# Run-time segment addressing in the path products and sums, and pacing of the indirect row gathers

A Trainium2 kernel in raw Bass, reviewed for correctness before it was run.

## The reference

~~~python
import numpy as np
import jax
import jax.numpy as jnp
def _softmax(x, axis=-1):
    return jax.nn.softmax(x, axis=axis)
def _gelu(x):
    return jax.nn.gelu(x, approximate=True)
def _silu(x):
    return jax.nn.silu(x)
def _sigmoid(x):
    return jax.nn.sigmoid(x)
def _layernorm(x, axis=-1, eps=1e-05):
    m = jnp.mean(x, axis=axis, keepdims=True)
    v = jnp.var(x, axis=axis, keepdims=True)
    return (x - m) / jnp.sqrt(v + eps)
def _scatter_add(tgt, idx, src, axis=0):
    return tgt.at[idx].add(src)
def _segment_sum(src, seg, n):
    return jax.ops.segment_sum(src, seg, n)
kernel_name = 'mk_gnn_ffn_d2_gnn_r32_cc86c4'
def setup_inputs(seed: int=0):
    np.random.seed(seed)
    _w = jnp.asarray
    def _rec_inputs():
        import jax
        import jax.numpy as jnp
        _gk = jax.random.key(seed)
        x = -0.0002928 + 1 * jax.random.normal(jax.random.fold_in(_gk, 1), (256, 512), jnp.float32)
        _s = jax.random.randint(jax.random.fold_in(_gk, 2), (2048,), 0, 256, jnp.int32)
        _d = jax.random.randint(jax.random.fold_in(_gk, 3), (2048,), 0, 256, jnp.int32)
        _loop = jnp.arange(256, dtype=jnp.int32)
        src = jnp.concatenate([_s, _d, _loop])
        dst = jnp.concatenate([_d, _s, _loop])
        _o = jnp.argsort(dst, stable=True)
        src = src[_o]
        dst = dst[_o]
        edge_attr_512 = -8.16379e-05 + 0.999858 * jax.random.normal(jax.random.fold_in(_gk, 12), (4352, 512), jnp.float32)
        return (x, src, dst, edge_attr_512)
    x, src, dst, edge_attr_512 = _rec_inputs()
    def _L0_gnn_setup():
        import jax, jax.numpy as jnp
        import numpy as np
        N = 256
        D = 512
        E = 8192
        STEPS = 3
        key = jax.random.key(seed)
        k1, k2, k3 = jax.random.split(key, 3)
        x = jax.random.normal(k1, (N, D), dtype=jnp.float32)
        edge_index = jax.random.randint(k2, (2, E), 0, N, dtype=jnp.int32)
        W = jax.random.normal(k3, (D, D), dtype=jnp.float32) / np.sqrt(D)
        b = jnp.zeros((D,), dtype=jnp.float32)
        diffusion_weights = jnp.ones((STEPS + 1,), dtype=jnp.float32) / (STEPS + 1)
        return {'x': x, 'edge_index': edge_index, 'W': W, 'b': b, 'diffusion_weights': diffusion_weights}
    _L0_gnn_all = _L0_gnn_setup()
    _L0_gnn_in = {k: v for k, v in _L0_gnn_all.items() if k in ('W', 'b', 'diffusion_weights')}
    del _L0_gnn_all
    def _L0_ffn_setup():
        import jax, jax.numpy as jnp
        import numpy as np
        G = 4
        EPG = 4
        E = 16
        KG = 2
        K = 2
        GTP = 0.9
        TP = 0.9
        SCALE = 1.0 / float(np.sqrt(G))
        def _routing_weights(xf, Wr, br, Wgate, bgate):
            N = xf.shape[0]
            gp = jax.nn.softmax(xf @ Wr + br, axis=-1)
            order = jnp.argsort(-gp, axis=-1)
            sp_k = jnp.take_along_axis(gp, order, axis=-1)[:, :KG]
            idx_k = order[:, :KG]
            act = jnp.cumsum(sp_k, axis=-1) <= GTP
            act = act.at[:, 0].set(True)
            mp = sp_k * act
            rn = mp / (jnp.sum(mp, axis=-1, keepdims=True) + 1e-09)
            w_group = jnp.zeros((N, G), xf.dtype).at[jnp.arange(N)[:, None], idx_k].set(rn)
            ep = jax.nn.softmax(jnp.einsum('nd,gde->nge', xf, Wgate) + bgate, axis=-1)
            eorder = jnp.argsort(-ep, axis=-1)
            esp = jnp.take_along_axis(ep, eorder, axis=-1)[:, :, :K]
            eidx = eorder[:, :, :K]
            eact = jnp.cumsum(esp, axis=-1) <= TP
            eact = eact.at[:, :, 0].set(True)
            emp = esp * eact
            ern = emp / (jnp.sum(emp, axis=-1, keepdims=True) + 1e-09)
            w_exp = jnp.zeros((N, G, EPG), xf.dtype).at[jnp.arange(N)[:, None, None], jnp.arange(G)[None, :, None], eidx].set(ern)
            return (w_group[:, :, None] * w_exp * SCALE).reshape(N, E)
        key = jax.random.key(seed)
        ks = jax.random.split(key, 6)
        B, T, D, H = (2, 1024, 512, 64)
        x = jax.random.normal(ks[0], (B, T, D), jnp.float32)
        Wr = jax.random.normal(ks[1], (D, G), jnp.float32) * 0.02
        br = jnp.zeros((G,), jnp.float32)
        Wgate = jax.random.normal(ks[2], (G, D, EPG), jnp.float32) * 0.02
        bgate = jnp.zeros((G, EPG), jnp.float32)
        W1 = jax.random.normal(ks[3], (E, D, H), jnp.float32) * 0.02
        W3 = jax.random.normal(ks[4], (E, D, H), jnp.float32) * 0.02
        W2 = jax.random.normal(ks[5], (E, H, D), jnp.float32) * 0.02
        return {'x': x, 'Wr': Wr, 'br': br, 'Wgate': Wgate, 'bgate': bgate, 'W1': W1, 'W3': W3, 'W2': W2}
    _L0_ffn_all = _L0_ffn_setup()
    _L0_ffn_in = {k: v for k, v in _L0_ffn_all.items() if k in ('Wr', 'br', 'Wgate', 'bgate', 'W1', 'W3', 'W2')}
    del _L0_ffn_all
    def _L1_gnn_setup():
        import jax, jax.numpy as jnp
        import numpy as np
        N_NODES = 625
        N_EDGES = 6250
        N_SEG = 16
        EXTENT = 32
        N_PATHS = 64
        OP_SIZE = N_SEG * EXTENT
        key = jax.random.key(seed)
        k1, k2, k3, k4, k5, k6 = jax.random.split(key, 6)
        x_nodes = jax.random.normal(k1, (N_NODES, OP_SIZE), dtype=jnp.float32)
        x_edges = jax.random.normal(k2, (N_EDGES, OP_SIZE), dtype=jnp.float32)
        path_coeffs = jax.random.normal(k3, (N_PATHS,), dtype=jnp.float32)
        src = jax.random.randint(k4, (N_EDGES,), 0, N_NODES, dtype=jnp.int64)
        dst = jax.random.randint(k5, (N_EDGES,), 0, N_NODES, dtype=jnp.int64)
        path_indices = jax.random.randint(k6, (N_PATHS, 3), 0, N_SEG, dtype=jnp.int64)
        return {'x_nodes': x_nodes, 'x_edges': x_edges, 'path_coeffs': path_coeffs, 'src': src, 'dst': dst, 'path_indices': path_indices}
    _L1_gnn_all = _L1_gnn_setup()
    _L1_gnn_in = {k: v for k, v in _L1_gnn_all.items() if k in ('path_coeffs', 'path_indices')}
    del _L1_gnn_all
    def _L1_ffn_setup():
        import jax, jax.numpy as jnp
        import numpy as np
        NEXPERTS = 16
        key = jax.random.key(seed)
        k1, k2, k3, k4 = jax.random.split(key, 4)
        B, S, D = (4, 64, 512)
        E, Sets, F = (16, 4, 32)
        scale = 0.02
        return {'x': jax.random.normal(k1, (B, S, D), dtype=jnp.float32), 'controller': jax.random.normal(k2, (D, E, Sets), dtype=jnp.float32) * scale, 'f1': jax.random.normal(k3, (D, E, Sets, F), dtype=jnp.float32) * scale, 'f2': jax.random.normal(k4, (E, Sets, F, D), dtype=jnp.float32) * scale}
    _L1_ffn_all = _L1_ffn_setup()
    _L1_ffn_in = {k: v for k, v in _L1_ffn_all.items() if k in ('controller', 'f1', 'f2')}
    del _L1_ffn_all
    return {'x': x, 'src': src, 'dst': dst, 'edge_attr_512': edge_attr_512, 'L0_gnn_W': _L0_gnn_in['W'], 'L0_gnn_b': _L0_gnn_in['b'], 'L0_gnn_diffusion_weights': _L0_gnn_in['diffusion_weights'], 'L0_ffn_Wr': _L0_ffn_in['Wr'], 'L0_ffn_br': _L0_ffn_in['br'], 'L0_ffn_Wgate': _L0_ffn_in['Wgate'], 'L0_ffn_bgate': _L0_ffn_in['bgate'], 'L0_ffn_W1': _L0_ffn_in['W1'], 'L0_ffn_W3': _L0_ffn_in['W3'], 'L0_ffn_W2': _L0_ffn_in['W2'], 'L1_gnn_path_coeffs': _L1_gnn_in['path_coeffs'], 'L1_gnn_path_indices': _L1_gnn_in['path_indices'], 'L1_ffn_controller': _L1_ffn_in['controller'], 'L1_ffn_f1': _L1_ffn_in['f1'], 'L1_ffn_f2': _L1_ffn_in['f2']}
def reference(x, src, dst, edge_attr_512, L0_gnn_W, L0_gnn_b, L0_gnn_diffusion_weights, L0_ffn_Wr, L0_ffn_br, L0_ffn_Wgate, L0_ffn_bgate, L0_ffn_W1, L0_ffn_W3, L0_ffn_W2, L1_gnn_path_coeffs, L1_gnn_path_indices, L1_ffn_controller, L1_ffn_f1, L1_ffn_f2):
    import jax
    import jax.numpy as jnp
    def _L0_gnn_ref(x, edge_index, W, b, diffusion_weights):
        import jax, jax.numpy as jnp
        import numpy as np
        N = 256
        D = 512
        E = 8192
        STEPS = 3
        h = x @ W + b
        row, col = (edge_index[0], edge_index[1])
        adj = jnp.zeros((N, N), dtype=h.dtype)
        adj = adj.at[row, col].set(1.0)
        adj = adj.at[col, row].set(1.0)
        adj = adj + jnp.eye(N, dtype=h.dtype)
        row_sum = adj.sum(axis=1, keepdims=True)
        adj = adj / jnp.maximum(row_sum, 1.0)
        out = diffusion_weights[0] * h
        cur = h
        for i in range(STEPS):
            cur = adj @ cur
            out = out + diffusion_weights[i + 1] * cur
        return jax.nn.relu(out)
    def _L0_ffn_ref(x, Wr, br, Wgate, bgate, W1, W3, W2):
        import jax, jax.numpy as jnp
        import numpy as np
        G = 4
        EPG = 4
        E = 16
        KG = 2
        K = 2
        GTP = 0.9
        TP = 0.9
        SCALE = 1.0 / float(np.sqrt(G))
        def _routing_weights(xf, Wr, br, Wgate, bgate):
            N = xf.shape[0]
            gp = jax.nn.softmax(xf @ Wr + br, axis=-1)
            order = jnp.argsort(-gp, axis=-1)
            sp_k = jnp.take_along_axis(gp, order, axis=-1)[:, :KG]
            idx_k = order[:, :KG]
            act = jnp.cumsum(sp_k, axis=-1) <= GTP
            act = act.at[:, 0].set(True)
            mp = sp_k * act
            rn = mp / (jnp.sum(mp, axis=-1, keepdims=True) + 1e-09)
            w_group = jnp.zeros((N, G), xf.dtype).at[jnp.arange(N)[:, None], idx_k].set(rn)
            ep = jax.nn.softmax(jnp.einsum('nd,gde->nge', xf, Wgate) + bgate, axis=-1)
            eorder = jnp.argsort(-ep, axis=-1)
            esp = jnp.take_along_axis(ep, eorder, axis=-1)[:, :, :K]
            eidx = eorder[:, :, :K]
            eact = jnp.cumsum(esp, axis=-1) <= TP
            eact = eact.at[:, :, 0].set(True)
            emp = esp * eact
            ern = emp / (jnp.sum(emp, axis=-1, keepdims=True) + 1e-09)
            w_exp = jnp.zeros((N, G, EPG), xf.dtype).at[jnp.arange(N)[:, None, None], jnp.arange(G)[None, :, None], eidx].set(ern)
            return (w_group[:, :, None] * w_exp * SCALE).reshape(N, E)
        B, T, D = x.shape
        xf = x.reshape(-1, D)
        tw = _routing_weights(xf, Wr, br, Wgate, bgate)
        out = jnp.zeros_like(xf)
        for e in range(E):
            h = jax.nn.silu(xf @ W1[e]) * (xf @ W3[e])
            out = out + tw[:, e:e + 1] * (h @ W2[e])
        return out.reshape(B, T, D)
    def _L1_gnn_ref(x_nodes, x_edges, path_coeffs, src, dst, path_indices):
        import jax, jax.numpy as jnp
        import numpy as np
        N_NODES = 625
        N_EDGES = 6250
        N_SEG = 16
        EXTENT = 32
        N_PATHS = 64
        OP_SIZE = N_SEG * EXTENT
        n_nodes = x_nodes.shape[0]
        x1 = x_nodes[src].reshape(-1, N_SEG, EXTENT)
        x2 = x_edges.reshape(-1, N_SEG, EXTENT)
        i1, i2, i3 = (path_indices[:, 0], path_indices[:, 1], path_indices[:, 2])
        contrib = path_coeffs[None, :, None] * x1[:, i1, :] * x2[:, i2, :]
        edge_out = jnp.zeros((x2.shape[0], N_SEG, EXTENT), x_nodes.dtype).at[:, i3, :].add(contrib)
        out = jnp.zeros((n_nodes, OP_SIZE), x_nodes.dtype).at[dst].add(edge_out.reshape(-1, OP_SIZE))
        return out
    def _L1_ffn_ref(x, controller, f1, f2):
        import jax, jax.numpy as jnp
        import numpy as np
        NEXPERTS = 16
        B, S, D = x.shape
        t = NEXPERTS
        grouped = x.reshape(B, S // t, t, D)
        cont_logits = jnp.einsum('bgtd,des->bgtes', grouped, controller)
        tie = jnp.linspace(0.0, 1e-06, t, dtype=x.dtype).reshape(t, 1, 1)
        cont_logits = cont_logits + tie
        cont_perm = (cont_logits == jnp.max(cont_logits, axis=-3, keepdims=True)).astype(x.dtype)
        intermediate = jnp.einsum('bgtd,desf->bgtesf', grouped, f1)
        inner = jnp.einsum('bgtesf,bgtes->bgesf', intermediate, cont_perm)
        inner = jax.nn.relu(inner)
        inter2 = jnp.einsum('bgesf,esfd->bgesd', inner, f2)
        result = jnp.einsum('bgesd,bgtes->bgtd', inter2, cont_perm)
        return result.reshape(B, S, D)
    edge_index = jnp.stack([src, dst])
    x = x + _L0_gnn_ref(_layernorm(x, axis=-1), edge_index, L0_gnn_W, L0_gnn_b, L0_gnn_diffusion_weights)
    x = x + _L0_ffn_ref(_layernorm(x, axis=-1)[None], L0_ffn_Wr, L0_ffn_br, L0_ffn_Wgate, L0_ffn_bgate, L0_ffn_W1, L0_ffn_W3, L0_ffn_W2)[0]
    x = x + _L1_gnn_ref(_layernorm(x, axis=-1), edge_attr_512, L1_gnn_path_coeffs, src, dst, L1_gnn_path_indices)
    x = x + _L1_ffn_ref(_layernorm(x, axis=-1)[None], L1_ffn_controller, L1_ffn_f1, L1_ffn_f2)[0]
    return x
_drawn_inputs = setup_inputs
def setup_inputs(seed=0):
    import zlib
    import numpy as np
    out = dict(_drawn_inputs(seed))
    spreads = {'L0_gnn_b': (0.0, 0.1),
     'L0_gnn_diffusion_weights': (0.25, 0.6),
     'L0_ffn_br': (0.0, 0.8),
     'L0_ffn_bgate': (0.0, 0.8)}
    factors = {'L0_ffn_Wr': 8.0,
     'L0_ffn_Wgate': 8.0,
     'L0_ffn_W1': 8.0,
     'L0_ffn_W3': 8.0,
     'L0_ffn_W2': 8.0,
     'L1_ffn_controller': 6.168,
     'L1_ffn_f1': 7.238,
     'L1_ffn_f2': 6.005}
    for name, (base, spread) in spreads.items():
        noise = np.random.default_rng([zlib.crc32(name.encode()), seed]).standard_normal(out[name].shape)
        drawn = base * np.exp(spread * noise) if base else spread * noise
        out[name] = jnp.asarray(drawn.astype(out[name].dtype))
    for name, factor in factors.items():
        out[name] = (out[name] * factor).astype(out[name].dtype)
    return out
~~~

## The kernel before

This version passed the check below.

Parts that the change does not touch are left out, as marked.

~~~python
import concourse.bass as bass
from concourse import mybir
from contextlib import ExitStack
def graph_and_experts(nc, x, src, dst, edge, gnn_w, gnn_b, diff_w, wr, br, wgate, bgate,
                      w1, w3, w2, coef, paths, ctrl, f1, f2, out):
    F32, BF16, I32 = mybir.dt.float32, mybir.dt.bfloat16, mybir.dt.int32
    ALU, ACT, AX = mybir.AluOpType, mybir.ActivationFunctionType, mybir.AxisListType
    P = 128
    N, D = x.shape
    H = N // P
    KC = D // P
    E = src.shape[0]
    T = E // P
    NP = coef.shape[0]
    U = 32
    NS = D // U
    G = wr.shape[1]
    EX = wgate.shape[1]
    HC = w2.shape[0] // P
    STEPS = diff_w.shape[0] - 1
    TG = 16
    NG = N // TG
    ES = ctrl.shape[1]
    FC = f2.shape[0] // P
    EQ = ES // FC
    FE = P // EQ
    PH = P // TG
    ROWQ = 4
    RQ = P // ROWQ
    EQX = EX // ROWQ
    QF = FC // EQ
    GR = 32 // TG
    NR = P // 32
    BLOCKS = [10, 14, 10]
    FIRST = [0, 10, 24]
    KEPT = [8, 6, 4]
    PT = 4
    PE_TILES = 7
    EARLY_CLEAR = 4
    PT2 = [k - PT for k in KEPT]
    ROW_PATHS = -(-NP // 3)
    COL_PATHS = -(-NP // 6)
    assert NS ** 6 <= 2 ** 24
    LEAD, REST_LEAD = 6, 11
    NB = len(BLOCKS)
    QT = -(-PE_TILES // 4)
    BMAX = max(BLOCKS)
    LATE = FIRST[2]
    SLOTS = 12
    OWN_SLOTS, XN_SLOTS, PART_SLOTS = 5, 2, 3
    DR = 5
    BEHIND = 14
    DIRECT = [16, 16, 0]
    SPLIT = 5
    OH_A, OH_B = 5, 9
    assert sum(BLOCKS) == T and STEPS == 3
    with ExitStack() as ctx:
        def sb(name, shape, dt=F32):
            return ctx.enter_context(nc.sbuf_tensor(name, shape, dt))
        def sem(name):
            return ctx.enter_context(nc.semaphore(name))
        psum = ctx.enter_context(nc.psum_tensor("psum", [P, 8 * 512], F32))
        bank = [psum[:, i * 512:(i + 1) * 512] for i in range(8)]
        def path_sums(k):
            return psum[:, bass.ds(k * PT + 4 * 512, PT * U)]
        def more_sums(b, k):
            return psum[:, bass.ds(k * PT2[b], PT2[b] * U)]
        xs = sb("xs", [P, H, D])
        xn = sb("xn", [P, H, D])
        edges = sb("edges", [P, T, D])
        src_t = sb("src_t", [P, H, PE_TILES * P], BF16)
        xn_rows = nc.dram_tensor("xn_rows", [N, D], F32, kind="Internal").ap()
        big = sb("big", [P, (2 * BLOCKS[0] + BLOCKS[1] + BLOCKS[1] - KEPT[1]) * D + T * N // 2 + 2 * T + 3 * NP])
        prod = sb("prod", [P, OWN_SLOTS, BMAX, U])
        dst_oh = sb("dst_oh", [P, DR, N])
        xparts = sb("xparts", [P, 3, H, D], BF16)
        ident = sb("ident", [P, P])
        iota_b = sb("iota_b", [P, N], BF16)
        node_id = sb("node_id", [P, H])
        zero_b = sb("zero_b", [P, P], BF16)
        coef_b = sb("coef_b", [P, NP])
        path_w = sb("path_w", [1, ROW_PATHS + 2 * COL_PATHS], I32)
        idx_f = sb("idx_f", [P, 2, T])
        stats = sb("stats", [P, H, 6])
        mv = sb("mv", [P, H, 2])
        rstd = sb("rstd", [P, H])
        root = sb("root", [P, H + 1])
        eps = sb("eps", [P, 1])
        small = prod[:].rearrange("p s t u -> p (s t u)")
        def extra_slots(room, n):
            return room[:, 0:n * BMAX * U].rearrange("p (s t u) -> p s t u", s=n, u=U)
# ... lines 92 to 96 left out
        def slot(n):
            return slots[n % SLOTS]
        def direct(b, p):
            return p < DIRECT[b]
        def carve(base, dt_size=4):
            at = [0]
            flat = base
            def take(shape, dt=F32):
                n = 1
                for s in shape:
                    n *= s
                words = n if dt != BF16 else (n + 1) // 2
                v = flat[:, at[0]:at[0] + words]
                at[0] += words
                assert at[0] <= flat.shape[1], (at[0], flat.shape)
                if dt != F32:
# ... lines 113 to 125 left out
        take = carve(big[:, :])
        x1g = [take([BLOCKS[0], D]), take([BLOCKS[1], D])]
        late_sums = take([BLOCKS[1] - KEPT[1], D])
        sum_room = [take([BLOCKS[0], D]), late_sums]
        dst_ohb = take([T, N], BF16)
        idx_i = take([2, T], I32)
        path_i = take([NP, 3], I32)[0:1]
        kept_sums = [sum_room[0][:, 0:KEPT[0], :], x1g[1][:, 0:KEPT[1], :], sum_room[0][:, 0:KEPT[2], :]]
        rest_sums = [sum_room[0][:, KEPT[0]:, :], sum_room[1], sum_room[0][:, KEPT[2]:, :]]
        take = carve(x1g[1][:, KEPT[1]:, :].rearrange("p t f -> p (t f)"))
        sum_parts = take([SPLIT, 3, D], BF16)
        late = edges[:, LATE:T, :].rearrange("p t f -> p (t f)")
        take = carve(late)
        xnT = take([KC, N])
# ... lines 140 to 163 left out
        w_cat = take([KC, G + EX])
        take = carve(edges[:, 0:LATE, :].rearrange("p t f -> p (t f)"))
        f1_sb = take([KC, f1.shape[1]])
        f2_lo = take([6, D])
# ... lines 168 to 180 left out
        yT = take([KC, FC, NG * EQ])
        back = take([H, QF, P])
        hid_x = take([2, EQ, P])
        hid_bd = take([FC, NG * EQ])
        made_rows = take([QF, H, D])
        def load_words(engine, lo, n):
            regs = [engine.alloc_register(f"{engine.engine.name}_word{load_words.made + i}") for i in range(n)]
            load_words.made += n
            engine.load(regs, path_w[0:1, lo:lo + n])
            return [engine.snap(r, donate=True, min_val=0, max_val=NS ** 6 - 1) for r in regs]
        load_words.made = 0
        def moved(engine, value, top):
            reg = engine.alloc_register(f"{engine.engine.name}_moved{load_words.made}")
            load_words.made += 1
            engine.reg_mov(reg, value)
            return engine.snap(reg, donate=True, min_val=0, max_val=top)
        def move_word(engine, words, i):
            words[i] = moved(engine, words[i], NS ** 6 - 1)
        def column(word, field):
            v = word
            if field:
                v = v // NS ** field
            if field < 5:
                v = v % NS
            return nc.s_assert_within(v * U, 0, (NS - 1) * U,
                                      skip_runtime_bounds_check_because="segment numbers are below the segments")
        def first_column(words, p):
            return column(words[p % ROW_PATHS], 2 * (p // ROW_PATHS))
        def out_column(words, p):
            return column(words[p % ROW_PATHS], 2 * (p // ROW_PATHS) + 1)
        def single_column(words, p):
            return column(words[p // 6], p % 6)
        def scatter_order(b):
            tiles = [FIRST[b] + i % BLOCKS[b] for i in range(KEPT[b], KEPT[b] + BLOCKS[b])]
            return [(FIRST[b] + i, t) for i, t in enumerate(tiles)]
        def tile_sums(b, t):
            i = t - FIRST[b]
            return kept_sums[b][:, i, :] if i < KEPT[b] else rest_sums[b][:, i - KEPT[b], :]
        def scatter_paths(b):
            n = BLOCKS[b - 1] if b else 0
            return [1 + i * (NP - 4) // n for i in range(n)]
        scatter_tile = {n: t for b in range(NB) for n, t in scatter_order(b)}
        split_tiles = [t for _, t in scatter_order(NB - 1)][BLOCKS[NB - 1] - SPLIT:]
        def gather_bank(t):
            return bank[(0, 1, 2, 4, 5, 6, 7, 3)[t % 8]]
        def copied_before(t):
            return (t + 1) // 2
        def sum_banks(b):
            return [4, 5, 6, 7] + list(range(PT2[b]))
        def banks_before(b):
            return sum(len(sum_banks(i)) for i in range(b))
# ... lines 232 to 257 left out
        gat_ps, gathered, gathered_odd = sem("gat_ps"), sem("gathered"), sem("gathered_odd")
        mults, sums, psums = sem("mults"), sem("sums"), sem("psums")
        cleared = [sem(f"cleared{b}") for b in range(NB)]
        block_ps, block_out = sem("block_ps"), sem("block_out")
# ... lines 262 to 269 left out
        xn_out, scaled, dst_made = sem("xn_out"), sem("scaled"), sem("dst_made")
        row_in = [sem(f"row_in{b}") for b in range(NB)]
        sel_ready, row_masks, res_ps = sem("sel_ready"), sem("row_masks"), sem("res_ps")
        hid_made, hidT_ps = sem("hid_made"), sem("hidT_ps")
        block = ctx.enter_context(nc.Block())
        def halves(ap):
            return ap.rearrange("(h p) f -> p h f", p=P)
        def rows(ap):
            return ap.rearrange("(c p) n -> p c n", p=P)
        edge_v = edge.rearrange("(p t) f -> p t f", p=P)
        @block.sync
        def _(sp):
# ... lines 282 to 290 left out
            sp.dma_start(w_cat[:, :, G:], rows(wgate)).then_inc(small_in, 16)
            sp.dma_start(coef_b[:], coef.rearrange("(o n) -> o n", o=1).broadcast_to([P, NP])).then_inc(small_in, 16)
            sp.dma_start(path_i, paths.rearrange("(o n) k -> o n k", o=1)).then_inc(path_in, 16)
            sp.dma_start(w1_sb, rows(w1)).then_inc(w1_in, 16)
            sp.dma_start(w3_sb, rows(w3)).then_inc(w3_in, 16)
            sp.dma_start(w2_sb, rows(w2)).then_inc(w2_in, 16)
            for b in range(NB - 1):
                t = FIRST[b]
                sp.dma_start(edges[:, t:t + BLOCKS[b], :], edge_v[:, t:t + BLOCKS[b], :]).then_inc(edge_in[b], 16)
            for h in range(H):
                sp.wait_ge(xn_ready, 2 * H + h + 1)
                sp.dma_start(xn_rows[h * P:(h + 1) * P, :], xn[:, h, :]).then_inc(xn_out, 16)
            for i, t in enumerate(range(LATE, T, 2)):
                sp.wait_ge(mults, 20 + 8 * i)
                sp.dma_start(edges[:, t:t + 2, :], edge_v[:, t:t + 2, :]).then_inc(edge_in[NB - 1], 16)
            sp.wait_ge(mults, NP * (NB - 1))
            sp.dma_start(ctrl_sb, rows(ctrl)).then_inc(ctrl_in, 16)
            w = f1.shape[1] // 2
            for i in range(2 * KC):
                sp.wait_ge(mults, NP * (NB - 1) + 4 + 5 * i)
                sp.dma_start(f1_sb[:, i // 2, i % 2 * w:(i % 2 + 1) * w], rows(f1)[:, i // 2, i % 2 * w:(i % 2 + 1) * w])\
                    .then_inc(f1_in, 16)
            for i in range(0, 6, 2):
                sp.wait_ge(mults, NP * (NB - 1) + 44 + 3 * i)
                sp.dma_start(f2_lo[:, i:i + 2, :], rows(f2)[:, i:i + 2, :]).then_inc(f2_in, 16)
            sp.wait_ge(mults, NP * NB)
            sp.dma_start(f2_hi, rows(f2)[:, 6:FC, :]).then_inc(f2b_in, 16)
            for h in range(H):
# ... lines 319 to 322 left out
        def _(pool):
            def eye_of(ap, base, made_at):
                pool.wait_ge(made, made_at)
                return nc.gpsimd.affine_select(out=ap, in_=ap, compare_op=ALU.not_equal, fill=1.0, base=base,
                                               pattern=[[-1, ap.shape[-1]]], channel_multiplier=1)
            nc.gpsimd.memset(ident[:], 0.0).then_inc(made, 1)
            nc.gpsimd.memset(ident_b, 0.0).then_inc(made, 1)
            nc.gpsimd.memset(eye, 0.0).then_inc(made, 1)
            nc.gpsimd.memset(zero_b[:], 0.0).then_inc(const, 1)
            nc.gpsimd.iota(iota_b[:], pattern=[[1, N]], base=0, channel_multiplier=0,
                           allow_small_or_imprecise_dtypes=True).then_inc(const, 1)
            nc.gpsimd.iota(node_id[:], pattern=[[P, H]], base=0, channel_multiplier=1,
                           allow_small_or_imprecise_dtypes=True).then_inc(const, 1)
            nc.gpsimd.memset(eps[:], 1e-5).then_inc(const, 1)
            eye_of(ident[:], 0, 1).then_inc(const, 1)
            eye_of(ident_b, 0, 2).then_inc(const, 1)
            for h in range(H):
                eye_of(eye[:, h, :], P * h, 3).then_inc(const, 1)
            pool.wait_ge(xn_ready, 2 * H)
            nc.gpsimd.memset(spread, 0.0).then_inc(made, 1)
            for j in range(ROWQ):
                pool.wait_ge(made, 4 + j)
                nc.gpsimd.affine_select(out=spread, in_=spread, compare_op=ALU.not_equal, fill=1.0, base=-j * (RQ + EQX),
                                        pattern=[[-1, EQX], [0, HC * P // EX]], channel_multiplier=1)\
                    .then_inc(sel_ready if j == ROWQ - 1 else made, 1)
            def gather_rows(b):
                if b == 0:
                    pool.wait_ge(xn_out, 16 * H)
                if b >= 2:
                    pool.wait_ge(mults, NP * (b - 1))
                for i in range(0 if b else PE_TILES, BLOCKS[b]):
                    nc.gpsimd.indirect_dma_start(
                        out=x1g[b % 2][:, i, :], out_offset=None, in_=xn_rows,
                        in_offset=bass.IndirectOffsetOnAxis(ap=idx_i[:, 0, FIRST[b] + i:FIRST[b] + i + 1], axis=0))\
                        .then_inc(row_in[b], 16)
            pool.wait_ge(cnt_ps, 1)
            nc.gpsimd.memset(rest_sums[0], 0.0).then_inc(cleared[0], 1)
            nc.gpsimd.memset(rest_sums[1][:, EARLY_CLEAR:, :], 0.0).then_inc(cleared[1], 1)
            gather_rows(0)
            gather_rows(1)
            gather_rows(2)
            pool.wait_ge(sums, NP * NB)
            pool.wait_ge(mults, NP * NB)
            nc.gpsimd.memset(select, 0.0).then_inc(made, 1)
            nc.gpsimd.iota(tie.rearrange("p (g t) -> p g t", t=TG), pattern=[[0, PH], [1, TG]], base=0,
                           channel_multiplier=0, allow_small_or_imprecise_dtypes=True).then_inc(sel_ready, 1)
            se_v = select.rearrange("k (c g e) -> k c g e", g=PH, e=EQ)
            for h in range(H):
                pool.wait_ge(made, 8 + h)
                nc.gpsimd.affine_select(out=se_v, in_=se_v, compare_op=ALU.not_equal, fill=1.0, base=-ES * h,
                                        pattern=[[-EQ, FC], [0, PH], [-1, EQ]], channel_multiplier=1)\
                    .then_inc(sel_ready if h else made, 1)
        @block.scalar
        def _(act):
            def root_of_variance(n, h):
                act.wait_ge(var_ready, H * n + h + 1)
# ... lines 379 to 417 left out
                nc.scalar.activation(xparts[:, 1, h, :], rest[:, h, :], ACT.Copy).then_inc(part_a, 1)
            def copy_gathered(t):
                act.wait_ge(gat_ps, t + 1)
                nc.scalar.activation(x1g[0][:, t, :], gather_bank(t), ACT.Copy).then_inc(gathered, 1)
            def one_hot(n):
                if n >= DR:
                    act.wait_ge(scattered, n - DR + 1)
                nc.scalar.activation(dst_oh[:, n % DR, :], dst_ohb[:, scatter_tile[n], :], ACT.Copy).then_inc(dst_made, 1)
            def scattered_at(n):
                b = max(i for i in range(NB) if FIRST[i] <= n)
                return NP * (b + 1) + scatter_paths(b + 1)[n - FIRST[b]]
            words = []
            def scale(n):
                b, p = n // NP, n % NP
                if not words:
                    act.wait_ge(packed, 3)
                    words.extend(load_words(act, ROW_PATHS, COL_PATHS))
                if p == DIRECT[b]:
                    act.wait_ge(edge_in[b], 16 if b < NB - 1 else 16 * (BLOCKS[b] // 2))
                if b and (p % 6 == 0 or p == DIRECT[b]):
                    move_word(act, words, p // 6)
                act.wait_ge(psums, n + 1 - SLOTS)
                act.wait_ge(sums, n + 1 - SLOTS)
                nc.scalar.activation(slot(n)[:, 0:BLOCKS[b], :],
                                     edges[:, FIRST[b]:FIRST[b] + BLOCKS[b], bass.ds(single_column(words, p), U)],
                                     ACT.Copy, scale=coef_b[:, p:p + 1]).then_inc(scaled, 1)
            def copy_sums(b, lo, hi):
                if b >= 2:
                    act.wait_ge(scattered, FIRST[b - 1])
                for i, q in enumerate(sum_banks(b)[lo:hi], lo):
                    act.wait_ge(block_ps, banks_before(b) + i + 1)
                    if i < PT:
                        nc.scalar.activation(
                            kept_sums[b][:, 0:PT, i * P:(i + 1) * P].rearrange("p t (k u) -> p k t u", u=U),
                            bank[q].rearrange("p (k t u) -> p k t u", t=PT, u=U), ACT.Copy).then_inc(block_out, 1)
                    else:
                        w = D // PT2[b]
                        nc.scalar.activation(
                            kept_sums[b][:, PT:KEPT[b], (i - PT) * w:(i - PT + 1) * w].rearrange("p t (k u) -> p k t u", u=U),
                            bank[q].rearrange("p (k t u) -> p k t u", t=PT2[b], u=U), ACT.Copy).then_inc(block_out, 1)
            act.wait_ge(small_in, 16 * 5)
            act.wait_ge(onehot, 2 * T)
            for n in range(DR):
                one_hot(n)
            for t in range(0, PE_TILES, 2):
                copy_gathered(t)
            for n in range(NP * NB):
                b, p = n // NP, n % NP
                if b == 1 and p == 0:
                    copy_sums(0, 0, 8)
                if b == 2 and p == 0:
                    act.wait_ge(scattered, FIRST[1])
                    for i in range(BLOCKS[b] - KEPT[b]):
                        nc.scalar.activation(rest_sums[b][:, i, :], zero_b[:, 0:1].broadcast_to([P, D]), ACT.Copy)\
                            .then_inc(cleared[b], 1)
                for m in range(DR, T - SPLIT):
                    if scattered_at(m - DR) + BEHIND == n:
                        one_hot(m)
                if not direct(b, p):
                    scale(n)
                if b == 2 and p == LEAD - 1:
                    copy_sums(1, 0, PT)
                if b == 2 and p == REST_LEAD - 1:
                    copy_sums(1, PT, 8)
            for m in range(DR, T - SPLIT):
                if scattered_at(m - DR) + BEHIND >= NP * NB:
# ... lines 484 to 509 left out
        def _(dve):
# ... lines 511 to 519 left out
            def normalise(h):
# ... lines 521 to 523 left out
                nc.vector.tensor_scalar(xn[:, h, :], xs[:, h, :], mv[:, h, 0:1], rstd[:, h:h + 1],
                                        ALU.subtract, ALU.mult).then_inc(xn_ready, 1)
            def copy_xnT(stage, to):
                dve.wait_ge(xnT_ps, 2 * stage + 2)
# ... lines 528 to 569 left out
            for h in range(H):
                nc.vector.tensor_scalar(cmat[:, h, :], adj[:, h, :], rinv[:, h, :], None, ALU.mult).then_inc(cmat_ready, 1)
            link(nc.vector.tensor_scalar(series2, adj, dw_b[:, 2:3], None, ALU.mult))
            dve.wait_ge(h_ps, 1)
            nc.vector.tensor_tensor(cur[:, 0, :], bank[2], bias_b, ALU.add).then_inc(h_ready, 1)
            src_one_hots(1, 2)
            dve.wait_ge(s2_ps, 1)
            for h in range(H):
                nc.vector.scalar_tensor_tensor(out=series2[:, h, :], in0=bank[1][:, h * N:(h + 1) * N], scalar=dw_b[:, 3:4],
                                               in1=series2[:, h, :], op0=ALU.mult, op1=ALU.add).then_inc(series2_ready, 1)
            nc.vector.tensor_scalar(series, adj, dw_b[:, 1:2], None, ALU.mult).then_inc(chain, 1)
            nc.vector.tensor_scalar(w0sum, rsum, dw_b[:, 0:1], None, ALU.mult).then_inc(chain, 1)
            links[0] += 2
            dve.wait_ge(chain, links[0])
            for h in range(H):
                link(nc.vector.scalar_tensor_tensor(out=series[:, h, :], in0=eye[:, h, :], scalar=w0sum[:, h, :],
                                                    in1=series[:, h, :], op0=ALU.mult, op1=ALU.add))
            dve.wait_ge(h_ps, 2)
            nc.vector.tensor_tensor(cur[:, 1, :], bank[3], bias_b, ALU.add).then_inc(h_ready, 1)
# ... lines 589 to 600 left out
            R = H * (1 + G)
# ... lines 602 to 617 left out
            link(nc.vector.reciprocal(mx, mx))
            link(nc.vector.tensor_tensor(p2, p2, mx.broadcast_to([P, R, G]), ALU.mult))
            def pairs():
                return room(R * G * G).rearrange("p (r i j) -> p r i j", i=G, j=G)
# ... lines 622 to 631 left out
            link(nc.vector.tensor_tensor(
                eq.rearrange("p r i j -> p r (i j)"), eq.rearrange("p r i j -> p r (i j)"),
                low.rearrange("p (o i) j -> p o (i j)", o=1).broadcast_to([P, R, G * G]), ALU.mult))
            link(nc.vector.tensor_tensor(gt, gt, eq, ALU.add))
            rank = room(R * G).rearrange("p (r k) -> p r k", k=G)
            link(nc.vector.tensor_reduce(rank.rearrange("p r (k o) -> p r k o", o=1), gt, AX.X, ALU.add))
            first, second = (room(R * G).rearrange("p (r k) -> p r k", k=G) for _ in range(2))
            s1, s2, keep = (room(R).rearrange("p (r o) -> p r o", o=1) for _ in range(3))
            link(nc.vector.scalar_tensor_tensor(out=first, in0=rank, scalar=0.0, in1=p2, op0=ALU.is_equal, op1=ALU.mult))
            link(nc.vector.scalar_tensor_tensor(out=second, in0=rank, scalar=1.0, in1=p2, op0=ALU.is_equal, op1=ALU.mult))
            link(nc.vector.tensor_reduce(s1, first, AX.X, ALU.add))
            link(nc.vector.tensor_reduce(s2, second, AX.X, ALU.add))
            link(nc.vector.tensor_tensor(keep, s1, s2, ALU.add))
            link(nc.vector.tensor_scalar(keep, keep, 0.9, None, ALU.is_le))
            link(nc.vector.tensor_tensor(s2, s2, keep, ALU.mult))
            link(nc.vector.tensor_tensor(second, second, keep.broadcast_to([P, R, G]), ALU.mult))
            link(nc.vector.tensor_tensor(first, first, second, ALU.add))
            link(nc.vector.scalar_tensor_tensor(out=s1, in0=s1, scalar=1e-9, in1=s2, op0=ALU.add, op1=ALU.add))
            link(nc.vector.reciprocal(s1, s1))
            link(nc.vector.tensor_tensor(first, first, s1.broadcast_to([P, R, G]), ALU.mult))
            tw = tw_sb.rearrange("p (h g k) -> p h g k", h=H, g=G)
            fh = first.rearrange("p (h r) k -> p h r k", h=H)
            for h in range(H):
                nc.vector.scalar_tensor_tensor(
                    out=tw[:, h], in0=fh[:, h, 0, :].rearrange("p (k o) -> p k o", o=1).broadcast_to([P, G, G]),
                    scalar=float(G) ** -0.5, in1=fh[:, h, 1:, :], op0=ALU.mult, op1=ALU.mult).then_inc(tw_ready, 1)
            def pack_paths():
                def part(lo, n):
                    return path_w[:, lo:lo + n].rearrange("o (n k) -> o n k", k=1)
                dve.wait_ge(path_in, 16)
                for field in range(1, 6):
                    for at, count, every in ((0, ROW_PATHS, 2), (ROW_PATHS, COL_PATHS, 1), (ROW_PATHS + COL_PATHS, COL_PATHS, 1)):
                        if every == 2:
                            of, k0, k = [range(f // 2 * count, min(f // 2 * count + count, NP)) for f in (0, field)], 0, (0, 2)[field % 2]
                        else:
                            of, k0 = [range(f, NP, 6) for f in (0, field)], 1 if at == ROW_PATHS else 2
                            k = k0
                        first, more = of
                        n = len(more)
                        last = nc.vector.scalar_tensor_tensor(
                            out=part(at, n), in0=path_i[:, more.start:more.stop:more.step, k:k + 1], scalar=float(NS ** field),
                            in1=part(at, n) if field > 1 else path_i[:, first.start:first.stop:first.step, k0:k0 + 1],
                            op0=ALU.mult, op1=ALU.add)
                        last.then_inc(packed if field == 5 else chain, 1)
                    if field < 5:
                        links[0] += 3
                        dve.wait_ge(chain, links[0])
            def hidden(c):
                dve.wait_ge(gated, c + 1)
                nc.vector.tensor_tensor(hT[:, c, :], gate[c % 2], bank[2 + c % 4][:, N:2 * N], ALU.mult).then_inc(hid, 1)
            for c in range(HC):
                if c == 2:
# ... lines 684 to 689 left out
                for j in {5: (0, 1, 2), 7: (3,)}.get(c, ()):
                    dve.wait_ge(tw_ps, j + 1)
                    dve.wait_ge(hid, 2 * j + 2)
                    v = hT[:, 2 * j:2 * j + 2, :].rearrange("p c n -> p (c n)")
                    nc.vector.tensor_tensor(v, v, bank[(0, 1, 6, 7)[j]], ALU.mult).then_inc(hid_w, 1)
            for h in range(H):
                dve.wait_ge(down_ps, h + 1)
                nc.vector.tensor_tensor(xs[:, h, :], xs[:, h, :], bank[2 + h], ALU.add).then_inc(x2_ready, 1)
                dve.wait_ge(x2_ready, h + 1)
                variance(h)
                normalise(h)
                for k in range(2):
                    dve.wait_ge(part_a, 2 * h + k + 1)
                    dve.wait_ge(xn_ready, 2 * H + h + 1)
                    if k:
                        dve.wait_ge(part_r, 2 * h + 1)
                    nc.vector.tensor_tensor((rest, xparts[:, 2])[k][:, h, :], (xn, rest)[k][:, h, :], xparts[:, k, h, :], ALU.subtract)\
                        .then_inc(part_r, 1)
            nc.vector.memset(rest_sums[1][:, 0:EARLY_CLEAR, :], 0.0).then_inc(cleared[1], 1)
            dve.wait_ge(packed, 3)
            words = [load_words(dve, 0, ROW_PATHS + -(-DIRECT[0] // 6))]
            for t in range(1, PE_TILES, 2):
                dve.wait_ge(gat_ps, t + 1)
                nc.vector.tensor_copy(x1g[0][:, t, :], gather_bank(t)).then_inc(gathered_odd, 1)
            dve.wait_ge(gathered_odd, PE_TILES // 2)
            words += [[None] * len(words[0]) for _ in range(1, NB)]
            def product_columns(n):
                b, p = divmod(n, NP)
                if b and p < ROW_PATHS:
                    words[b][p] = moved(dve, words[b - 1][p], NS ** 6 - 1)
                cols = [first_column(words[b], p)]
                if direct(b, p):
                    if b and p % 6 == 0:
                        words[b][ROW_PATHS + p // 6] = moved(dve, words[b - 1][ROW_PATHS + p // 6], NS ** 6 - 1)
                    cols.append(single_column(words[b][ROW_PATHS:], p))
                return [moved(dve, c, (NS - 1) * U) for c in cols]
            def multiply(n, cols):
                b, p = divmod(n, NP)
                tiles, xg = BLOCKS[b], x1g[b % 2]
                if p == 0:
                    if b == 0:
                        dve.wait_ge(gathered, copied_before(PE_TILES))
                        dve.wait_ge(xn_out, 16 * H)
                    dve.wait_ge(row_in[b], 16 * (tiles if b else tiles - PE_TILES))
                    if DIRECT[b]:
                        dve.wait_ge(edge_in[b], 16)
                v = slot(n)[:, 0:tiles, :]
                if direct(b, p):
                    if n >= SLOTS:
                        dve.wait_ge(psums, n + 1 - SLOTS)
                    nc.vector.scalar_tensor_tensor(
                        out=v, in0=xg[:, 0:tiles, bass.ds(cols[0], U)], scalar=coef_b[:, p:p + 1],
                        in1=edges[:, FIRST[b]:FIRST[b] + tiles, bass.ds(cols[1], U)], op0=ALU.mult, op1=ALU.mult).then_inc(mults, 1)
                    return
                dve.wait_ge(scaled, sum(not direct(*divmod(m, NP)) for m in range(n + 1)))
                nc.vector.tensor_tensor(v, xg[:, 0:tiles, bass.ds(cols[0], U)], v, ALU.mult).then_inc(mults, 1)
            def add(n):
                b, p = divmod(n, NP)
                if p == 0:
                    dve.wait_ge(mults, n + 1)
                    dve.wait_ge(cleared[b], b + 1 if b < NB - 1 else BLOCKS[b] - KEPT[b])
                if n:
                    dve.wait_ge(sums, n)
                v = rest_sums[b][:, :, bass.ds(out_column(words[b], p), U)]
                nc.vector.tensor_tensor(v, v, slot(n)[:, KEPT[b]:BLOCKS[b], :], ALU.add).then_inc(sums, 1)
            multiply(0, product_columns(0))
            cols = product_columns(1)
            for n in range(NP * NB):
                if n + 1 < NP * NB:
                    multiply(n + 1, cols)
                if n + 2 < NP * NB:
                    cols = product_columns(n + 2)
                add(n)
            for i in range(SPLIT + 1):
                if i < SPLIT:
                    v = tile_sums(NB - 1, split_tiles[i])
                    dve.wait_ge(hi_done, i + 1)
                    nc.vector.tensor_tensor(v, v, sum_parts[:, i, 0, :], ALU.subtract).then_inc(left_done, 1)
                if i:
                    dve.wait_ge(mid_done, i)
                    nc.vector.tensor_tensor(sum_parts[:, i - 1, 2, :], tile_sums(NB - 1, split_tiles[i - 1]),
                                            sum_parts[:, i - 1, 1, :], ALU.subtract).then_inc(lo_done, 1)
            dve.wait_ge(mults, NP * NB)
            def fold(to, of, k):
                return nc.vector.tensor_reduce(to.rearrange("p (e o) -> p e o", o=1), of.rearrange("p (a e) -> p e a", e=k), AX.X,
                                               ALU.add)
            def count_runs(to, of, k):
                return nc.vector.tensor_reduce(to.rearrange("p (e o) -> p e o", o=1), of.rearrange("p (e a) -> p e a", e=k), AX.X,
                                               ALU.add)
            link(fold(set_of, ident[:], EQ))
            link(count_runs(row_sets, ident[:], P // EQ))
            link(fold(row_group, row_sets, PH))
            link(count_runs(group_of, ident[:], PH))
            fold(pair_of, group_of, GR).then_inc(row_masks, 1)
            nc.vector.tensor_copy(set_wide.rearrange("p (e f) -> p e f", f=FE),
                                  set_of.rearrange("p (e o) -> p e o", o=1).broadcast_to([P, EQ, FE])).then_inc(row_masks, 1)
# ... lines 786 to 798 left out
            link(nc.vector.scalar_tensor_tensor(out=logit, in0=tie, scalar=1e-6 / (TG - 1), in1=bank[4][:, 0:P],
                                                op0=ALU.mult, op1=ALU.add))
            lg = logit.rearrange("p (g t) -> p g t", t=TG)
            tp = top.rearrange("p (g o) -> p g o", o=1)
# ... lines 803 to 809 left out
            for k in range(GR):
                nc.vector.tensor_scalar(perm_r[:, :, :, k, :].rearrange("p h c e -> p (h c) e"),
                                        bank[5][:, 0:P].rearrange("p (c e) -> p c e", e=EQ), pair_of[:, k:k + 1], None, ALU.mult)\
                    .then_inc(bd_ready, 1)
            for i in range(1, H * NR, 2):
# ... lines 815 to 817 left out
            for h in range(H):
                dve.wait_ge(pf_ps, h + 1)
                nc.vector.tensor_tensor(
                    back[:, h], bank[h].rearrange("p (a n) -> p a n", n=P),
                    group_wide.rearrange("p (a n) -> p a n", a=1).broadcast_to([P, QF, P]), ALU.mult).then_inc(back_ready, 1)
            for k in range(2):
                dve.wait_ge(in_ps, k + 1)
                nc.vector.scalar_tensor_tensor(
                    out=hid_x[:, k], in0=bank[2 + k].rearrange("p (a n) -> p a n", n=P), scalar=0.0,
                    in1=set_wide.rearrange("p (a n) -> p a n", a=1).broadcast_to([P, EQ, P]),
                    op0=ALU.max, op1=ALU.mult).then_inc(hid_made, 1)
            for q in range(QF):
                dve.wait_ge(rows_ps, H * q + 2)
# ... lines 831 to 835 left out
        def _(pe):
# ... lines 837 to 840 left out
            def transpose_xn(stage):
                for h in range(H):
# ... lines 843 to 845 left out
                    for kc in range(KC):
                        last = nc.tensor.transpose(bank[kc // 2][:, (kc % 2) * N + h * P:(kc % 2) * N + (h + 1) * P],
                                                   xn[:, h, kc * P:(kc + 1) * P], ident[:])
                        if h == H - 1 and kc % 2 == 1:
                            last.then_inc(xnT_ps, 1)
                if stage:
# ... lines 852 to 984 left out
            for b in range(NB):
# ... lines 986 to 997 left out
                for p in range(NP):
                    if b and p % 6 == 0:
                        move_word(pe, words, p // 6)
                    to = single_column(words, p)
                    pe.wait_ge(mults, NP * b + p + 1)
                    product = slot(NP * b + p)
                    last = mm(path_sums(to), ident[:], product[:, 0:PT].rearrange("p t u -> p (t u)"),
# ... lines 1005 to 1085 left out
def kernel(**inputs):
# ... lines 1087 to 1090 left out
    E, D, HID = a["L0_ffn_W1"].shape
# ... lines 1092 to 1102 left out
    args = [nc.dram_tensor(f"in_{k}", v.shape, mybir.dt.from_np(v.dtype), kind="ExternalInput").ap()
            for k, v in arrays.items()]
    out = nc.dram_tensor("out", a["x"].shape, mybir.dt.float32, kind="ExternalOutput").ap()
# ... lines 1106 to 1109 left out
~~~

## The change

Run-time columns are now carried as plain segment numbers from 0 to 15. Each operand is viewed as segments and indexed with a one-segment dynamic slice, so the scale by the segment width sits in the access pattern and not in register arithmetic. The Vector engine no longer computes its columns ahead into moved registers; each multiply forms them where it uses them. The GpSimd row gathers of the second and third blocks are paced so that about two are outstanding at a time, which keeps the DMA engines free for other loads.

~~~diff
--- before.py
+++ after.py
@@ -49,8 +49,9 @@
     SLOTS = 12
     OWN_SLOTS, XN_SLOTS, PART_SLOTS = 5, 2, 3
     DR = 5
     BEHIND = 14
+    FLIGHT = 2
     DIRECT = [16, 16, 0]
     SPLIT = 5
     OH_A, OH_B = 5, 9
     assert sum(BLOCKS) == T and STEPS == 3
@@ -61,11 +62,12 @@
             return ctx.enter_context(nc.semaphore(name))
         psum = ctx.enter_context(nc.psum_tensor("psum", [P, 8 * 512], F32))
         bank = [psum[:, i * 512:(i + 1) * 512] for i in range(8)]
         def path_sums(k):
-            return psum[:, bass.ds(k * PT + 4 * 512, PT * U)]
+            return psum[:, 4 * 512:].rearrange("p (s e) -> p s e", e=PT * U)[:, bass.ds(k, 1), :].rearrange("p o e -> p (o e)")
         def more_sums(b, k):
-            return psum[:, bass.ds(k * PT2[b], PT2[b] * U)]
+            n = PT2[b] * U
+            return psum[:, 0:NS * n].rearrange("p (s e) -> p s e", e=n)[:, bass.ds(k, 1), :].rearrange("p o e -> p (o e)")
         xs = sb("xs", [P, H, D])
         xn = sb("xn", [P, H, D])
         edges = sb("edges", [P, T, D])
         src_t = sb("src_t", [P, H, PE_TILES * P], BF16)
@@ -201,10 +203,12 @@
             if field:
                 v = v // NS ** field
             if field < 5:
                 v = v % NS
-            return nc.s_assert_within(v * U, 0, (NS - 1) * U,
+            return nc.s_assert_within(v, 0, NS - 1,
                                       skip_runtime_bounds_check_because="segment numbers are below the segments")
+        def segment(ap, seg):
+            return ap.rearrange("p t (s u) -> p t s u", u=U)[:, :, bass.ds(seg, 1), :].rearrange("p t o u -> p t (o u)")
         def first_column(words, p):
             return column(words[p % ROW_PATHS], 2 * (p // ROW_PATHS))
         def out_column(words, p):
             return column(words[p % ROW_PATHS], 2 * (p // ROW_PATHS) + 1)
@@ -350,8 +354,10 @@
                     pool.wait_ge(xn_out, 16 * H)
                 if b >= 2:
                     pool.wait_ge(mults, NP * (b - 1))
                 for i in range(0 if b else PE_TILES, BLOCKS[b]):
+                    if b and i >= FLIGHT:
+                        pool.wait_ge(row_in[b], 16 * (i - FLIGHT + 1))
                     nc.gpsimd.indirect_dma_start(
                         out=x1g[b % 2][:, i, :], out_offset=None, in_=xn_rows,
                         in_offset=bass.IndirectOffsetOnAxis(ap=idx_i[:, 0, FIRST[b] + i:FIRST[b] + i + 1], axis=0))\
                         .then_inc(row_in[b], 16)
@@ -438,9 +444,9 @@
                     move_word(act, words, p // 6)
                 act.wait_ge(psums, n + 1 - SLOTS)
                 act.wait_ge(sums, n + 1 - SLOTS)
                 nc.scalar.activation(slot(n)[:, 0:BLOCKS[b], :],
-                                     edges[:, FIRST[b]:FIRST[b] + BLOCKS[b], bass.ds(single_column(words, p), U)],
+                                     segment(edges[:, FIRST[b]:FIRST[b] + BLOCKS[b], :], single_column(words, p)),
                                      ACT.Copy, scale=coef_b[:, p:p + 1]).then_inc(scaled, 1)
             def copy_sums(b, lo, hi):
                 if b >= 2:
                     act.wait_ge(scattered, FIRST[b - 1])
@@ -712,20 +718,14 @@
                 dve.wait_ge(gat_ps, t + 1)
                 nc.vector.tensor_copy(x1g[0][:, t, :], gather_bank(t)).then_inc(gathered_odd, 1)
             dve.wait_ge(gathered_odd, PE_TILES // 2)
             words += [[None] * len(words[0]) for _ in range(1, NB)]
-            def product_columns(n):
+            def multiply(n):
                 b, p = divmod(n, NP)
                 if b and p < ROW_PATHS:
                     words[b][p] = moved(dve, words[b - 1][p], NS ** 6 - 1)
-                cols = [first_column(words[b], p)]
-                if direct(b, p):
-                    if b and p % 6 == 0:
-                        words[b][ROW_PATHS + p // 6] = moved(dve, words[b - 1][ROW_PATHS + p // 6], NS ** 6 - 1)
-                    cols.append(single_column(words[b][ROW_PATHS:], p))
-                return [moved(dve, c, (NS - 1) * U) for c in cols]
-            def multiply(n, cols):
-                b, p = divmod(n, NP)
+                if b and p % 6 == 0 and direct(b, p):
+                    words[b][ROW_PATHS + p // 6] = moved(dve, words[b - 1][ROW_PATHS + p // 6], NS ** 6 - 1)
                 tiles, xg = BLOCKS[b], x1g[b % 2]
                 if p == 0:
                     if b == 0:
                         dve.wait_ge(gathered, copied_before(PE_TILES))
@@ -736,30 +736,28 @@
                 v = slot(n)[:, 0:tiles, :]
                 if direct(b, p):
                     if n >= SLOTS:
                         dve.wait_ge(psums, n + 1 - SLOTS)
+                    i2 = single_column(words[b][ROW_PATHS:], p)
                     nc.vector.scalar_tensor_tensor(
-                        out=v, in0=xg[:, 0:tiles, bass.ds(cols[0], U)], scalar=coef_b[:, p:p + 1],
-                        in1=edges[:, FIRST[b]:FIRST[b] + tiles, bass.ds(cols[1], U)], op0=ALU.mult, op1=ALU.mult).then_inc(mults, 1)
+                        out=v, in0=segment(xg[:, 0:tiles, :], first_column(words[b], p)), scalar=coef_b[:, p:p + 1],
+                        in1=segment(edges[:, FIRST[b]:FIRST[b] + tiles, :], i2), op0=ALU.mult, op1=ALU.mult).then_inc(mults, 1)
                     return
                 dve.wait_ge(scaled, sum(not direct(*divmod(m, NP)) for m in range(n + 1)))
-                nc.vector.tensor_tensor(v, xg[:, 0:tiles, bass.ds(cols[0], U)], v, ALU.mult).then_inc(mults, 1)
+                nc.vector.tensor_tensor(v, segment(xg[:, 0:tiles, :], first_column(words[b], p)), v, ALU.mult).then_inc(mults, 1)
             def add(n):
                 b, p = divmod(n, NP)
                 if p == 0:
                     dve.wait_ge(mults, n + 1)
                     dve.wait_ge(cleared[b], b + 1 if b < NB - 1 else BLOCKS[b] - KEPT[b])
                 if n:
                     dve.wait_ge(sums, n)
-                v = rest_sums[b][:, :, bass.ds(out_column(words[b], p), U)]
+                v = segment(rest_sums[b], out_column(words[b], p))
                 nc.vector.tensor_tensor(v, v, slot(n)[:, KEPT[b]:BLOCKS[b], :], ALU.add).then_inc(sums, 1)
-            multiply(0, product_columns(0))
-            cols = product_columns(1)
+            multiply(0)
             for n in range(NP * NB):
                 if n + 1 < NP * NB:
-                    multiply(n + 1, cols)
-                if n + 2 < NP * NB:
-                    cols = product_columns(n + 2)
+                    multiply(n + 1)
                 add(n)
             for i in range(SPLIT + 1):
                 if i < SPLIT:
                     v = tile_sums(NB - 1, split_tiles[i])
~~~

## The check

The check is the build for the chip, then a run in the instruction-level simulator with its race detector on. The run must end, and the outputs must be finite and agree with the reference within bounds. The ways it can end:

A. it passes
B. a data race: two accesses to the same memory (SBUF, PSUM or DRAM) that nothing orders, a PSUM bank conflict among them
C. a semaphore race: a wait that different increments can meet, or an increment or clear that is not ordered with a wait and can change what the wait sees
D. deadlock or hang: instructions wait on each other for ever, whether the build finds the cycle, the simulator stops, or the run times out
E. NaN or inf turns up in an output or on the way
F. wrong values: finite, but they differ from the reference by more than the check allows
G. a read of memory that was never written or still holds another tile's data, or an access out of bounds
H. the build refuses the kernel: no space, an operand or instruction that the hardware rules do not allow, or a check of the builder such as low-precision accumulation
I. the chip stops the program with an error

## The review, before the run

**Gather pacing (most doubtful).** `gather_rows(b)` now runs `pool.wait_ge(row_in[b], 16 * (i - FLIGHT + 1))` before gather `i` for `b >= 1`. Every gather of a block does `.then_inc(row_in[b], 16)` on the same semaphore.

- Block 1 at i = 2: gathers 0 and 1 have been issued with no wait between them, and the wait is for 16. Gather 0 alone, gather 1 alone, or a mix of their per-engine increments can meet it.
- i = 3 waits for 32 with gathers 0, 1 and 2 issued, so any two of the three can meet it. The same holds up to i = 13, which waits for 192 with 13 issued (208 possible).
- Block 2 repeats this for i = 2..9, with waits 16..128.

Nothing orders one gather's completion before another's. The Trainium skill's "DMA: Bandwidth & Descriptors" says that two DMAs in flight on one semaphore make an intermediate count ambiguous, because a later DMA's early engine completions fill it. It also says that sharing a queue does not order completions.

The visible older DMA waits mostly avoid this. `row_in[b]` is waited for at its block total, late `edge_in` at `16 * (BLOCKS[b] // 2)`, and `xn_out` at `16 * H`. `f2_in` and `f2b_in` are kept apart. The new wait is the first visible one at a partial count with several DMAs outstanding.

No data hangs on the partial count. DVE still waits for `16 * (tiles if b else tiles - PE_TILES)`: 48, 224 and 160, which are the exact totals. Values should therefore be right, and the exposure is to the detector's semaphore rule. If the detector treats one GpSimd queue as first-in first-out, the wait is harmless.

**Deadlock.** Each paced wait needs only gathers already issued (at most 192 of 208, and 128 of 144). Block 2's `pool.wait_ge(mults, NP * (b - 1))` needs block 0's 64 products, which do not depend on block 2. Safe.

**Reuse of x1g.** Block 2 refills `x1g[0]` after 64 multiplies, as before. Pacing only delays writes. Safe.

**PSUM addresses.** Old `path_sums` started at 2048 + 32·seg·4; the new one starts at 2048 + 128·seg. Old `more_sums` started at 32·seg·PT2; the new one steps by `PT2[b] * U`, which is 128 or 64. Addresses are identical, and each window stays inside one 512-word bank. `PT2[2]` is 0, so `more_sums(2, ·)` would split by zero. Its call site is not shown, but the old form would have been an empty output there, so a guard is expected.

**segment().** A width of 512 splits into 16 by 32. The one-segment slice has step 32 over a run of 32, so merging `(o u)` is contiguous. Strides, counts and offset match the old `bass.ds(col, U)`. The bound `NS - 1` with length 1 fits a dimension of 16. A rearrange applied to a pattern with a run-time offset is the only build risk here.

**Words on DVE.** `multiply` still moves `words[b][p]` for p < 22 before first use. It moves direct words at p = 0, 6 and 12, giving indices 22..24 of a list of 25. `add(63)` still uses `words[0][19]` after `multiply(64)` creates `words[1][0]`. `out_column` in block b reads words that the same block's multiply already moved. Dropping the look-ahead columns lowers register pressure.

**Slots.** The waits on `psums`, `scaled`, `sums` and `mults` are unchanged, and the order multiply(n+1), add(n) is kept. Safe.

**Numerics and uninitialised reads.** Same operations, operands and dtypes. `cleared[b]` still gates the first add.

The place that deserves the least trust is the partial-count `row_in[b]` wait in `gather_rows`.

A 0.29, B 0.03, C 0.56, D 0.02, E 0.01, F 0.03, G 0.01, H 0.04, I 0.01

Forecast: C.

## The result

The version failed with a semaphore race.

~~~text
SemaphoreRace: Pool (I-178) waits for semaphore $196 row_in1 >= 16, which can be met by Pool (I-172) (incremented it to 16) and also by Pool (I-175) (incremented it to 32): on hardware the wait may pass after either.
~~~

## The repair

A later version passed the same check. Against the failing version:

~~~diff
--- before.py
+++ after.py
@@ -44,19 +44,18 @@
     LEAD, REST_LEAD = 6, 11
     NB = len(BLOCKS)
     QT = -(-PE_TILES // 4)
     BMAX = max(BLOCKS)
     LATE = FIRST[2]
     SLOTS = 12
     OWN_SLOTS, XN_SLOTS, PART_SLOTS = 5, 2, 3
     DR = 5
     BEHIND = 14
-    FLIGHT = 2
     DIRECT = [16, 16, 0]
     SPLIT = 5
     OH_A, OH_B = 5, 9
     assert sum(BLOCKS) == T and STEPS == 3
     with ExitStack() as ctx:
         def sb(name, shape, dt=F32):
             return ctx.enter_context(nc.sbuf_tensor(name, shape, dt))
         def sem(name):
             return ctx.enter_context(nc.semaphore(name))
@@ -349,20 +348,18 @@
                 nc.gpsimd.affine_select(out=spread, in_=spread, compare_op=ALU.not_equal, fill=1.0, base=-j * (RQ + EQX),
                                         pattern=[[-1, EQX], [0, HC * P // EX]], channel_multiplier=1)\
                     .then_inc(sel_ready if j == ROWQ - 1 else made, 1)
             def gather_rows(b):
                 if b == 0:
                     pool.wait_ge(xn_out, 16 * H)
                 if b >= 2:
                     pool.wait_ge(mults, NP * (b - 1))
                 for i in range(0 if b else PE_TILES, BLOCKS[b]):
-                    if b and i >= FLIGHT:
-                        pool.wait_ge(row_in[b], 16 * (i - FLIGHT + 1))
                     nc.gpsimd.indirect_dma_start(
                         out=x1g[b % 2][:, i, :], out_offset=None, in_=xn_rows,
                         in_offset=bass.IndirectOffsetOnAxis(ap=idx_i[:, 0, FIRST[b] + i:FIRST[b] + i + 1], axis=0))\
                         .then_inc(row_in[b], 16)
             pool.wait_ge(cnt_ps, 1)
             nc.gpsimd.memset(rest_sums[0], 0.0).then_inc(cleared[0], 1)
             nc.gpsimd.memset(rest_sums[1][:, EARLY_CLEAR:, :], 0.0).then_inc(cleared[1], 1)
             gather_rows(0)
             gather_rows(1)
~~~

## Which parts matter

Each of these was run through the same check:

- only the part of the repair at lines 358 to 359 (from `if b and i >= FLIGHT:`) of the failing version: passed the check

## Why

**The fault.** The added lines in `gather_rows` cause it:

`if b and i >= FLIGHT:`
`pool.wait_ge(row_in[b], 16 * (i - FLIGHT + 1))`

Every gather of a block raises the same semaphore, `.then_inc(row_in[b], 16)`, and the new wait asks for a count below what the gathers already issued can give.

The message can be counted out for block 1. With `FLIGHT = 2`, trips i = 0 and i = 1 issue their gathers with no paced wait. At i = 2 Pool waits for 16 · (2 − 2 + 1) = 16.

That is the reported wait, `row_in1 >= 16`. In the message I-172 takes the semaphore to 16 and I-175 takes it to 32, so these are the gathers of trips 0 and 1. Both are in flight and nothing orders their completions. Either can meet the wait, which therefore does not say which gather has landed.

The same shape repeats. Trip i waits for 16 · (i − 1) with 16 · i issued, up to i = 13 with 192 of 208. Block 2 does so up to i = 9 with 128 of 144. The tool named only the first of these. Block 0 never takes the branch, because of `if b and`.

Issue order on the Pool queue does not help. The Trainium skill's "DMA: Bandwidth & Descriptors" says DMAs on one queue are not ordered in completion, and that two in flight on one semaphore let a later one's early engine increments fill the count.

The wait also does not give the bound its arithmetic suggests. When 16 is reached at i = 2, the increments may be spread over both gathers and neither need be complete. A third gather could then join two that are still running.

**The repair.** It deletes the conditional wait and the constant. The run with only the part at lines 358 to 359 passed, so removing the wait is sufficient. Dropping `FLIGHT = 2` has nothing to do with the failure, since the name is then unused.

This cures the race by removing the ambiguous wait. It does not replace the pacing: gathers within blocks 1 and 2 are again issued without waiting for one another. The remaining visible consumer is DVE's `dve.wait_ge(row_in[b], 16 * (tiles if b else tiles - PE_TILES))`. It asks for 48, 224 and 160, the full totals of 3, 14 and 10 gathers, so only completion of all of them can meet it.

The rest of the change stays in the passing version: `segment`, the new `path_sums` and `more_sums`, and the Vector engine code without `product_columns`. None of it caused the failure.

**Keeping the pacing (not run).** Give each of blocks 1 and 2 `FLIGHT` semaphores, and leave block 0, whose trips start at 7, as it is. Gather i would increment number i % 2 and first wait on it for 16 · (i // 2). At that wait only those i // 2 gathers have been issued on the semaphore, so the count is exact. DVE would then wait on both: 112 each for block 1 and 80 each for block 2.

**Not settled.** No run shows whether pacing the gathers gains any time.

## On a chip

Probably no wrong values: the paced wait only delays the issue of further gathers, and the visible reader waits for the block's full total. On the chip the wait could pass with no gather complete, so the bound on outstanding gathers would not hold; this rests on the code and on the DMA skill page's account of shared completion semaphores, not on a chip run.

## The review in hindsight

The forecast was right. The deciding step was to set each paced wait beside the gathers already issued: "Block 1 at i = 2: gathers 0 and 1 have been issued with no wait between them, and the wait is for 16." That is the reported wait and the reported pair of increments.

The review also separated this from the data. It checked that DVE waits for 48, 224 and 160, and concluded that values would be right and that only the semaphore rule was at risk.

It left the chance of a pass at 0.29, on the thought that the detector might treat one GpSimd queue as first-in first-out. The page it relied on already says that a shared queue does not order completions, and the tool's message treats the two gathers as unordered.

## What to carry to other kernels

When a change adds a wait to pace DMAs, count for each trip how many increments have been issued on that semaphore and how many the wait asks for. If DMAs not yet known complete can supply more than it needs, different completions can meet it, and sharing one queue does not order them. Wait for the exact total issued, or give each in-flight slot its own semaphore. Apply this to waits that guard no data too: this one was refused although the reader of the data waited for the full total.
